# A change to a kernel

A Trainium2 kernel in raw Bass. Each change is traced through the code before it is run; then its result is given, and at the end why.

## The inputs

From the reference program:

~~~python
kernel_name = 'mk_rec_standalone_d1_rec_r8_a6f00c'
_drawn_inputs = setup_inputs
def setup_inputs(seed: int=0):
    np.random.seed(seed)
    _w = jnp.asarray
    def _rec_inputs():
        import jax
        import jax.numpy as jnp
        _rk = jax.random.key(seed)
        r_sequence_ids = jax.random.randint(jax.random.fold_in(_rk, 1), (1024, 200), 35, 109962, jnp.int32)
        return r_sequence_ids
    r_sequence_ids = _rec_inputs()
    def _L0_rec_setup():
        import jax, jax.numpy as jnp
        import numpy as np
        N_ITEMS = 12500
        HIDDEN = 512
        BATCH = 64
        SEQ = 200
        key = jax.random.key(seed)
        k1, k2, k3 = jax.random.split(key, 3)
        sequence_ids = jax.random.randint(k1, (BATCH, SEQ), 0, 13750, dtype=jnp.int64 if jax.config.jax_enable_x64 else jnp.int32)
        emb_table = jax.random.normal(k2, (N_ITEMS, HIDDEN), dtype=jnp.float32) * 0.02
        proj_w = jax.random.normal(k3, (HIDDEN, N_ITEMS), dtype=jnp.float32) * 0.02
        proj_b = jnp.zeros((N_ITEMS,), dtype=jnp.float32)
        return {'sequence_ids': sequence_ids, 'emb_table': emb_table, 'proj_w': proj_w, 'proj_b': proj_b}
    _L0_rec_all = _L0_rec_setup()
    _L0_rec_in = {k: v for k, v in _L0_rec_all.items() if k in ('emb_table', 'proj_w', 'proj_b')}
    del _L0_rec_all
    return {'r_sequence_ids': r_sequence_ids, 'L0_rec_emb_table': _L0_rec_in['emb_table'], 'L0_rec_proj_w': _L0_rec_in['proj_w'], 'L0_rec_proj_b': _L0_rec_in['proj_b']}
def setup_inputs(seed=0):
    import zlib
    import numpy as np
    out = dict(_drawn_inputs(seed))
    spreads = {'L0_rec_proj_b': (0.0, 0.1)}
    factors = {'L0_rec_emb_table': 2.918, 'L0_rec_proj_w': 2.914}
    for name, (base, spread) in spreads.items():
        noise = np.random.default_rng([zlib.crc32(name.encode()), seed]).standard_normal(out[name].shape)
        drawn = base * np.exp(spread * noise) if base else spread * noise
        out[name] = jnp.asarray(drawn.astype(out[name].dtype))
    for name, factor in factors.items():
        out[name] = (out[name] * factor).astype(out[name].dtype)
    return out
~~~

## The kernel

This version passes the check below. Parts that the changes do not touch are left out, as marked.

~~~python
import concourse.bass as bass
from concourse import mybir
from contextlib import ExitStack
def mean_embedding_projection(nc, ids, table, proj, bias, out, FAST=26,
                              JOIN=(0, 10, 14, 17, 20, 22, 24, 26)):
    F32, F32R, BF16 = mybir.dt.float32, mybir.dt.float32r, mybir.dt.bfloat16
    I32, U32 = mybir.dt.int32, mybir.dt.uint32
    ALU, ACT, AX = mybir.AluOpType, mybir.ActivationFunctionType, mybir.AxisListType
    P = 128
    USERS, SEQ = ids.shape
    ITEMS, HID = table.shape
    TILES = USERS // P
    K = HID // P
    TOP = 8
    BW = 500
    NB = ITEMS // BW
    BACK = 1
    TURNS = TOP // BACK
    ROUNDS = 5
    SORTED = ROUNDS * TOP
    REST = SORTED - FAST
    REST_AT = 14
    LISTED = -(-FAST // TOP) * TOP
    RAW, SPLIT, BIAS, ROWS, PLACED, BANKS = 2, 5, 4, 12, 2, 6
    CH = 2
    ON_PE, DIAGS = ((0, FAST), (18, FAST), (24, FAST)), 4
    RAW_MORE, MORE_LOADS = 2, 16
    ACT_TILES, BOTH_TILES = 1, 5
    PART_AT = (0, 32, 64)
    BIAS_ROWS = PART_AT[-1] + NB
    COLS = FAST * TILES
    GROUP, STAGE = 1, 11
    AGAIN = LISTED - FAST
    MORE = -(-(SEQ - FAST) // TOP)
    KEY_OPS = 4
    SORT_OPS = KEY_OPS + 2 * ROUNDS
    SORT_NEXT, SELECT_NEXT = (1, 5, 9, 13, 17), 19
    TURN_AHEAD, MEAN_AHEAD, REST_AHEAD, SUM_AHEAD = 1, 3, 3, 3
    RAW_AT = TILES * (SEQ + -(-(SEQ - FAST) // TOP))
    VALUES, PLACE, TOTALS, BEFORE = P, P + REST, 2 * P, 2 * P + 2 * TILES
    assert NB * BW == ITEMS and FAST % CH == 0 and ROWS % CH == 0 and STAGE * GROUP * BW >= TILES * SEQ
    assert len(SORT_NEXT) == ROUNDS and PLACE < TOTALS
    assert NB <= PART_AT[1] and BIAS_ROWS <= P
    start = [max(0, q - (SPLIT - 1)) if t else 0 for t, q in enumerate(JOIN)]
    LOADS = start[-1] + NB
    steps = []
    for q in range(LOADS):
        for t in range(1, TILES):
            if JOIN[t] == q:
                steps += [(x, t, 1) for x in range(start[t], q)]
# ... lines 51 to 53 left out
    UNITS = len(units)
# ... lines 55 to 57 left out
    joined = [min(r for r, (_, x) in enumerate(units) if x == t) for t in range(TILES)]
    stores, at = [], 0
    for q, first, n in steps:
# ... lines 61 to 69 left out
    by_pe = [j in pe_columns[t] for t in range(TILES) for j in range(FAST)]
# ... lines 71 to 73 left out
    GATHER_LEAD = 5
    LATE_LOAD, REST_FIRST_AT = 7, 18
    def column_due(c):
        t, j = divmod(c, FAST)
        if by_pe[c]:
            return joined[t] - 2
        begin, end = joined[t - 1] - 2 if t > 1 else 0, joined[t] - SUM_AHEAD
        return begin + (end - begin) * j // (dve_last[t] - FAST * t)
    ONCE = RAW + RAW_MORE
    raw_slot = [q if q <= ONCE else (q - 1) % ONCE if q < MORE_LOADS else q % RAW for q in range(LOADS)]
    raw_turn = [sum(raw_slot[x] == raw_slot[q] for x in range(q + 1)) for q in range(LOADS)]
    raw_last = [max((x for x in range(q) if raw_slot[x] == raw_slot[q]), default=None) for q in range(LOADS)]
    assert MORE_LOADS < JOIN[TILES // 2] and RAW_AT + BW <= (STAGE - K) * BW
    split_due = [None] * SPLIT + [min(last_unit[q - SPLIT] + 1, first_unit[q] - 1) for q in range(SPLIT, LOADS)]
    w_view = proj.rearrange("(k p) n -> p k n", p=P)
    out_view = out.rearrange("(m p) n -> p m n", p=P)
    ids_view = ids.rearrange("(m p) s -> p m s", p=P)
    bias_view = bias.rearrange("(b n) -> b n", n=BW)
    ctx = ExitStack()
    with ctx:
        def sb(name, shape, dt):
            return ctx.enter_context(nc.sbuf_tensor(name, shape, dt))
        def sem(name):
            return ctx.enter_context(nc.semaphore(name))
        ids_sb = sb("ids_sb", [P, TILES, SEQ], I32)
        shift = sb("shift", [P, SEQ], F32)
        key = sb("key", [P, SEQ], F32)
        top = sb("top", [P, TILES, SORTED], F32)
        index = sb("index", [P, TILES, SORTED], U32)
        count = sb("count", [P, TILES], F32)
# ... lines 104 to 115 left out
        before = sb("before", [P, TILES], F32)
# ... lines 117 to 125 left out
        bias_parts = sb("bias_parts", [BIAS_ROWS, BW], BF16)
        pick = sb("pick", [BIAS_ROWS, NB], BF16)
        placed = sb("placed", [P, PLACED, P], F32)
        rank = sb("rank", [P, 1], F32)
        chosen = sb("chosen", [P, REST], F32)
        value = sb("value", [P, 1], F32)
        rest_index = sb("rest_index", [P, TILES], U32)
        rest_rows = sb("rest_rows", [P, HID], F32)
        rest_mean = sb("rest_mean", [P, HID], F32)
        rows = sb("rows", [P, ROWS, HID], F32)
        mean = sb("mean", [P, HID], F32)
        ident = sb("ident", [P, P], F32)
        with ExitStack() as over_means:
            raw_more = []
            for part in ("hi", "lo"):
                over_means.enter_context(nc.sbuf_tensor(f"before_raw_{part}", [P, TILES // 2, K * P], F32))
                raw_more.append(over_means.enter_context(nc.sbuf_tensor(f"raw_at_{part}", [P, K, BW], F32)))
                over_means.enter_context(nc.sbuf_tensor(f"behind_raw_{part}", [P, TILES // 2 * K * P - K * BW], F32))
        mean_hi = sb("mean_hi", [P, TILES, K * P], F32R)
        mean_lo = sb("mean_lo", [P, TILES, K * P], F32R)
        fb_key = sb("fb_key", [P, SEQ + AGAIN], F32)
        fb_top = sb("fb_top", [P, TOP], F32)
        fb_index = sb("fb_index", [P, TOP], U32)
        fb_rows = sb("fb_rows", [P, BACK, HID], F32)
        w_raw = sb("w_raw", [P, RAW, K, BW], F32)
        with ExitStack() as over_halves:
            last_halves = []
            for part in ("hi", "lo"):
                over_halves.enter_context(nc.sbuf_tensor(f"before_diags_{part}", [P, SPLIT - 1, K, BW], F32))
                last_halves.append(over_halves.enter_context(nc.sbuf_tensor(f"diags_at_{part}", [P, K * BW], F32)))
        w_hi = sb("w_hi", [P, SPLIT, K, BW], F32R)
        w_lo = sb("w_lo", [P, SPLIT, K, BW], F32R)
        bias_sb = sb("bias_sb", [P, BIAS, BW], F32)
        stage = sb("stage", [P, STAGE, GROUP, BW], F32)
        slot_row = diag[:, 0].bitcast(I32)
        first_diags = [half[:, P * i:P * (i + 1)] for half in last_halves for i in range(K * BW // P)]
        start_area = stage[:].rearrange("p g m n -> p (g m n)")
        valid = start_area[:, 0:TILES * SEQ].rearrange("p (t s) -> p t s", t=TILES)
        over = start_area[:, TILES * SEQ:TILES * (SEQ + MORE)].rearrange("p (t r) -> p t r", t=TILES)
        raw_once = start_area[:, (STAGE - K) * BW:].rearrange("p (k n) -> p k n", k=K)
        bias_raw = start_area[0:BIAS_ROWS, RAW_AT:RAW_AT + BW]
        acc = ctx.enter_context(nc.psum_tensor("acc", [P, BANKS, 512], F32))
        turned = ctx.enter_context(nc.psum_tensor("turned", [P, K * P], F32))
        sums = ctx.enter_context(nc.psum_tensor("sums", [P, HID], F32))
        overs = sums[0:1]
        first_list = acc[:, BANKS - 1]
        s_ids0 = sem("first_ids_loaded")
        s_ids = sem("ids_loaded")
# ... lines 174 to 194 left out
        s_added = sem("columns_added_by_tensor")
        s_summed = sem("columns_summed")
        s_cleared = sem("sums_cleared")
        s_mean = sem("means_ready")
        s_turned = sem("means_turned")
        s_mean_hi = sem("mean_hi_ready")
        s_mean_lo = sem("mean_lo_ready")
# ... lines 202 to 211 left out
        s_moved_by_act = sem("banks_freed_by_act")
        s_moved_by_dve = sem("banks_freed_by_dve")
        s_masks = sem("masks_ready")
        s_diag = sem("diagonals_ready")
        s_bias_zero = sem("bias_rows_zeroed")
        s_bias_raw = sem("bias_rows_loaded")
        s_bias_hi = sem("bias_high_ready")
        s_bias_parts = sem("bias_split_steps")
        s_pick = sem("pick_steps")
        s_stored = [sem(f"stored{i}") for i in range(STAGE)]
        block = ctx.enter_context(nc.Block())
        def further(engine, t):
            return engine.value_load(need[0:1, t + TILES:t + TILES + 1], min_val=0, max_val=MORE)
        def further_before(engine, t):
            return engine.value_load(need[0:1, t:t + 1], min_val=0, max_val=MORE * TILES)
        def wait_moved(engine, r):
            engine.wait_ge(s_moved_by_act if by_act[r] else s_moved_by_dve, nth_moved[r] + 1)
        def wait_used(engine, c):
            engine.wait_ge(s_added if by_pe[c] else s_summed, nth[c] + 1)
        def raw(q):
            if raw_slot[q] == ONCE:
                return raw_once
            return w_raw[:, raw_slot[q]] if raw_slot[q] < RAW else raw_more[raw_slot[q] - RAW][:]
        def diagonal_of(c):
            return first_diags[c] if c < FAST else diag[:, nth[c] % DIAGS]
        def list_of(t):
            return turned if t else first_list
        @block.sync
        def _(sp):
            def load_w(q):
                if raw_last[q] is not None:
                    sp.wait_ge(s_w_lo, raw_last[q] + 1)
                sp.dma_start(raw(q), w_view[:, :, bass.ts(q % NB, BW)]).then_inc(s_raw[raw_slot[q]], 16)
            def load_bias(i):
                if i >= BIAS:
                    wait_moved(sp, late_last[i - BIAS])
                sp.dma_start(bias_sb[:, i % BIAS], bias_view[late[i] % NB:late[i] % NB + 1].to_broadcast([P, BW])).then_inc(
                    s_bias[i % BIAS], 16)
            def store(g):
                r, q, first, n = stores[g]
                wait_moved(sp, r + n - 1)
                sp.dma_start(out_view[:, first:first + n, bass.ts(q % NB, BW)],
                             stage[:, g % STAGE, 0:n]).then_inc(s_stored[g % STAGE], 16)
            sp.dma_start(ids_sb[:, 0], ids_view[:, 0]).then_inc(s_ids0, 16)
            sp.dma_start(ids_sb[:, 1:], ids_view[:, 1:]).then_inc(s_ids, 16)
            for q in range(RAW):
                load_w(q)
            sp.wait_ge(s_bias_zero, 1)
            for at in PART_AT:
                sp.dma_start(bias_raw[at:at + NB], bias_view).then_inc(s_bias_raw, 16)
            first_loads = [q for q in range(LOADS) if raw_last[q] is None or raw_last[q] < SPLIT]
            for q in first_loads[RAW:]:
                if q == LATE_LOAD:
                    sp.wait_ge(s_rows[(FAST - 1) % ROWS], 16 * ((FAST - 1) // ROWS + 1))
                load_w(q)
                if q == ONCE:
                    for i in range(BIAS):
                        load_bias(i)
            sp.wait_ge(s_bias_parts, 3)
            for r in range(UNITS):
                for g in range(len(stores)):
                    if stores[g][0] + stores[g][3] - 1 == r:
                        store(g)
                for q in range(len(first_loads), LOADS):
                    if split_due[raw_last[q]] == r:
                        load_w(q)
                for i in range(BIAS, len(late)):
                    if r == late_last[i - BIAS]:
                        load_bias(i)
            for i in range(STAGE):
                sp.wait_ge(s_stored[i], 16 * len(range(i, len(stores), STAGE)))
        @block.gpsimd
        def _(pool):
            def alone():
                pool.sem_inc(s_pool_passed, 1)
            pool.memset(ident[:], 0.0).then_inc(s_ident, 1)
            pool.wait_ge(s_ident, 1)
            pool.affine_select(out=ident[:], in_=ident[:], compare_op=ALU.not_equal, fill=1.0, base=0,
                               pattern=[[-1, P]], channel_multiplier=1).then_inc(s_ident, 1)
            pool.iota(limit[:], pattern=[[TOP, MORE]], base=FAST, channel_multiplier=0).then_inc(s_ident, 1)
            pool.iota(slot_row, pattern=[[1, P]], base=0, channel_multiplier=0).then_inc(s_ident, 1)
            pool.iota(slot_col[:], pattern=[[1, 1]], base=0, channel_multiplier=1).then_inc(s_ident, 1)
            pool.memset(ones_b[:], 1.0).then_inc(s_ident, 1)
            pool.wait_ge(s_ident, 6)
            pool.affine_select(out=earlier[:], in_=ones_b[:], compare_op=ALU.is_ge, fill=0.0, base=-1,
                               pattern=[[1, P]], channel_multiplier=-1).then_inc(s_ident, 1)
            def gather(dst, column):
                return pool.indirect_dma_start(
                    out=dst, out_offset=None, in_=table,
                    in_offset=bass.IndirectOffsetOnAxis(ap=column, axis=0),
                    bounds_check=ITEMS - 1, oob_is_err=False)
            for t in range(TILES):
                for j in range(FAST):
                    c = FAST * t + j
                    if j == REST_AT:
                        pool.wait_ge(s_rest_index, t + 1)
                        if t:
                            pool.wait_ge(s_rest, t)
                        else:
                            pool.wait_ge(s_rest_zeroed, 1)
                        alone()
                        gather(rest_rows[:], rest_index[:, t:t + 1]).then_inc(s_rest_rows, 16)
                    if j % TOP == 0:
                        pool.wait_ge(s_index, ROUNDS * t + j // TOP + 1)
                    if c % CH == 0:
                        if c < ROWS:
                            pool.wait_ge(s_zeroed, c // CH + 1)
                        else:
                            wait_used(pool, c - ROWS + CH - 1)
                        if t > 1 and column_due(c) > GATHER_LEAD:
                            wait_moved(pool, column_due(c) - GATHER_LEAD - 1)
                        alone()
                    elif j % TOP == 0:
                        alone()
                    gather(rows[:, c % ROWS], index[:, t, j:j + 1]).then_inc(s_rows[c % ROWS], 16)
                pool.wait_ge(s_need, 1)
                rounds = further(pool, t)
                with pool.If(rounds > 0):
                    rounds_before = further_before(pool, t)
                    with pool.Fori(0, rounds) as r:
                        for turn in range(TURNS):
                            pool.wait_ge(s_fb_go, TURNS * (rounds_before + r) + (turn + 1))
                            alone()
                            for c in range(BACK):
                                gather(fb_rows[:, c], fb_index[:, BACK * turn + c:BACK * turn + c + 1]).then_inc(
                                    s_fb_rows, 16)
        @block.scalar
        def _(act):
            def clear(g):
                nc.scalar.activation(rows[:, CH * g:CH * (g + 1)].rearrange("p c d -> p (c d)"),
                                     zero[:, 0:1].to_broadcast([P, CH * HID]), ACT.Copy).then_inc(s_zeroed, 1)
            def diagonal(c):
                if nth[c] >= len(pe_columns[0]) + DIAGS:
                    act.wait_ge(s_added, nth[c] - DIAGS + 1)
                t, j = divmod(c, FAST)
                nc.scalar.activation(diagonal_of(c), ident[:], ACT.Copy, scale=mask[:, t, j:j + 1]).then_inc(s_diag, 1)
            def move_out(r):
                g = max(x for x in range(len(stores)) if stores[x][0] <= r)
                if r == stores[g][0] and g >= STAGE:
                    act.wait_ge(s_stored[g % STAGE], 16 * (g // STAGE))
                act.wait_ge(s_product, r + 1)
                nc.scalar.activation(stage[:, g % STAGE, r - stores[g][0]], acc[:, r % BANKS, 0:BW],
                                     ACT.Copy).then_inc(s_moved_by_act, 1)
            def w_high(q):
                if q >= SPLIT:
                    act.wait_ge(s_product, last_unit[q - SPLIT] + 1)
                if q == SPLIT - 1:
                    act.wait_ge(s_added, len(pe_columns[0]))
                act.wait_ge(s_raw[raw_slot[q]], 16 * raw_turn[q])
                nc.scalar.activation(w_hi[:, q % SPLIT], raw(q), ACT.Copy).then_inc(s_w_hi, 1)
            def mean_high(t):
                act.wait_ge(s_turned, t + 1)
                if t == TILES // 2:
                    act.wait_ge(s_w_lo, MORE_LOADS)
                nc.scalar.activation(mean_hi[:, t], turned[:], ACT.Copy).then_inc(s_mean_hi, 1)
            def place(t):
                act.wait_ge(s_rest_index, t + 1)
                nc.scalar.activation(placed[:, t % PLACED], list_of(t)[:, 0:P], ACT.Copy).then_inc(s_placed, 1)
            def rest_share(t):
                if t < len(ON_PE):
                    act.wait_ge(s_added, sum(len(x) for x in pe_columns[0:t + 1]))
                act.wait_ge(s_rest, t + 1)
                nc.scalar.activation(rest_mean[:], turned[:], ACT.Copy,
                                     scale=inv_count[:, t:t + 1]).then_inc(s_rest_mean, 1)
            act.wait_ge(s_const, 1)
            for g in range(ROWS // CH):
                clear(g)
            nc.scalar.activation(rest_rows[:], zero[:, 0:1].to_broadcast([P, HID]), ACT.Copy).then_inc(s_rest_zeroed, 1)
            w_high(0)
            act.wait_ge(s_masks, 2)
            for c in pe_columns[0][0:8]:
                diagonal(c)
            w_high(1)
            act.wait_ge(s_bias_raw, 16 * len(PART_AT))
            nc.scalar.activation(bias_parts[:], bias_raw, ACT.Copy).then_inc(s_bias_hi, 1)
            for c in pe_columns[0][8:]:
                diagonal(c)
# ... lines 389 to 393 left out
            for r in range(UNITS):
# ... lines 395 to 398 left out
                for t in range(1, TILES):
                    if r + (2 if t < len(ON_PE) else REST_AHEAD) == joined[t]:
                        rest_share(t)
                for c in range(FAST, COLS):
                    if by_pe[c] and column_due(c) == r + 1:
                        diagonal(c)
                for q in range(SPLIT, LOADS):
                    if split_due[q] == r:
                        w_high(q)
                if by_act[r]:
                    move_out(r)
        @block.vector
        def _(dve):
            def alone():
                dve.sem_inc(s_dve_passed, 1)
            def keys(dst, t, step, at):
                dve.tensor_scalar(shift[:], ids_sb[:, t], 0.0, float(ITEMS), ALU.is_lt, ALU.mult).then_inc(step, 1)
                dve.wait_ge(step, at + 1)
                dve.tensor_tensor(dst, shift[:], ids_sb[:, t], ALU.add).then_inc(step, 1)
                dve.wait_ge(step, at + 2)
                dve.tensor_scalar(dst, dst, 0.0, -1.0, ALU.max, ALU.mult).then_inc(step, 1)
                dve.wait_ge(step, at + 3)
                dve.tensor_scalar(dst, dst, float(ITEMS), 0.0, ALU.add, ALU.max).then_inc(step, 1)
                dve.wait_ge(step, at + 4)
            def sort(t, r):
                at = SORT_OPS * t
                if r == 0:
                    keys(key[:], t, s_sort, at)
                eight = top[:, t, TOP * r:TOP * (r + 1)]
                dve.max(eight, key[:]).then_inc(s_sort, 1)
                dve.wait_ge(s_sort, at + KEY_OPS + 2 * r + 1)
                dve.tensor_scalar(index[:, t, TOP * r:TOP * (r + 1)], eight, -1.0, float(ITEMS),
                                  ALU.mult, ALU.add).then_inc(s_index, 1)
                dve.match_replace(key[:], eight, key[:], -1.0).then_inc(s_sort, 1)
                dve.wait_ge(s_sort, at + KEY_OPS + 2 * r + 2)
            def add_further(t):
                rounds = further(dve, t)
                with dve.If(rounds > 0):
# ... lines 437 to 439 left out
                    for r in range(LISTED // TOP):
                        dve.max(fb_top[:], fb_key[:, 0:SEQ]).then_inc(s_fb[t], 1)
                        dve.wait_ge(s_fb[t], at + 2 * r + 1)
                        dve.match_replace(fb_key[:, 0:SEQ], fb_top[:], fb_key[:, 0:SEQ], -1.0).then_inc(s_fb[t], 1)
                        dve.wait_ge(s_fb[t], at + 2 * r + 2)
                    at += 2 * (LISTED // TOP) + 1
                    dve.tensor_copy(fb_key[:, SEQ:], fb_top[:, TOP - AGAIN:]).then_inc(s_fb[t], 1)
                    dve.wait_ge(s_fb[t], at)
                    per_round = TOP + 2
                    with dve.Fori(0, rounds) as r:
                        step = per_round * r + at
                        dve.max(fb_top[:], fb_key[:]).then_inc(s_fb[t], 1)
                        dve.wait_ge(s_fb[t], step + 1)
                        alone()
                        dve.match_replace(fb_key[:], fb_top[:], fb_key[:], -1.0).then_inc(s_fb[t], 1)
                        dve.tensor_scalar(fb_index[:], fb_top[:], -1.0, float(ITEMS), ALU.mult, ALU.add)
                        for turn in range(TURNS):
# ... lines 457 to 459 left out
                            for c in range(BACK):
                                dve.tensor_tensor(sums[:], sums[:], fb_rows[:, c], ALU.add).then_inc(s_fb[t], 1)
                                dve.wait_ge(s_fb[t], step + (2 + BACK * turn + c + 1))
                            alone()
            def add_column(c):
                t, j = divmod(c, FAST)
                dve.wait_ge(s_rows[c % ROWS], 16 * (c // ROWS + 1))
                if j == 0:
                    dve.wait_ge(s_mean, t)
                    dve.tensor_scalar(sums[:], rows[:, c % ROWS], mask[:, t, j:j + 1], None, ALU.mult).then_inc(s_summed, 1)
                else:
                    dve.wait_ge(s_summed, nth[c])
                    dve.scalar_tensor_tensor(sums[:], rows[:, c % ROWS], mask[:, t, j:j + 1], sums[:], ALU.mult,
                                             ALU.add).then_inc(s_summed, 1)
            def choose(t):
                if t:
                    dve.wait_ge(s_listed, t)
                dve.tensor_scalar(select[:], slots[:], through[:, t:t + 1], None, ALU.is_lt).then_inc(s_select, 1)
                dve.wait_ge(s_select, 2 * t + 1)
                dve.scalar_tensor_tensor(select[:], slots[:], before[:, t:t + 1], select[:], ALU.is_ge,
                                         ALU.mult).then_inc(s_select, 1)
            def fill_slots(t):
                dve.wait_ge(s_listed, t + 1)
                dve.tensor_scalar(rank[:], list_of(t)[:, PLACE:PLACE + 1], -1.0, own_slot[:], ALU.mult, ALU.add).then_inc(s_slot, 1)
                dve.wait_ge(s_slot, 3 * t + 1)
                dve.scalar_tensor_tensor(chosen[:], slots[:, 0:REST], rank[:], list_of(t)[:, VALUES:VALUES + REST],
                                         ALU.is_equal, ALU.mult).then_inc(s_slot, 1)
                dve.wait_ge(s_slot, 3 * t + 2)
                dve.tensor_reduce(value[:], chosen[:], AX.X, ALU.add).then_inc(s_slot, 1)
                dve.wait_ge(s_slot, 3 * t + 3)
                dve.tensor_scalar(rest_index[:, t:t + 1], value[:], -1.0, float(ITEMS),
                                  ALU.mult, ALU.add).then_inc(s_rest_index, 1)
            def sum_further(t):
                if t:
                    dve.wait_ge(s_summed, nth[dve_last[t]] + 1)
                else:
                    dve.memset(sums[:], 0.0).then_inc(s_cleared, 1)
                    dve.wait_ge(s_cleared, 1)
                add_further(t)
            def first_mean():
                dve.tensor_scalar(rest_mean[:], sums[:], inv_count[:, 0:1], None, ALU.mult).then_inc(s_further_mean, 1)
                dve.wait_ge(s_further_mean, 1)
                dve.wait_ge(s_rest, 1)
                dve.wait_ge(s_added, len(pe_columns[0]))
                dve.scalar_tensor_tensor(mean[:], turned[:], inv_count[:, 0:1], rest_mean[:], ALU.mult,
                                         ALU.add).then_inc(s_mean, 1)
            def mean_of(t):
                dve.wait_ge(s_turned, t)
                dve.wait_ge(s_rest_mean, t)
                dve.scalar_tensor_tensor(mean[:], sums[:], inv_count[:, t:t + 1], rest_mean[:], ALU.mult,
                                         ALU.add).then_inc(s_mean, 1)
            def mean_low(t):
                dve.wait_ge(s_mean_hi, t + 1)
                dve.tensor_tensor(mean_lo[:, t], turned[:], mean_hi[:, t].bitcast(F32), ALU.subtract).then_inc(
                    s_mean_lo, 1)
            def w_low(q):
                dve.wait_ge(s_w_hi, q + 1)
                half = K // 2
                dve.tensor_tensor(w_lo[:, q % SPLIT, 0:half], raw(q)[:, 0:half],
                                  w_hi[:, q % SPLIT, 0:half].bitcast(F32), ALU.subtract)
                dve.tensor_tensor(w_lo[:, q % SPLIT, half:], raw(q)[:, half:],
                                  w_hi[:, q % SPLIT, half:].bitcast(F32), ALU.subtract).then_inc(s_w_lo, 1)
            def move_out(r):
                q, _ = units[r]
                g = max(x for x in range(len(stores)) if stores[x][0] <= r)
                i = late.index(q)
                if r == late_first[i]:
                    dve.wait_ge(s_bias[i % BIAS], 16 * (i // BIAS + 1))
                if r == stores[g][0] and g >= STAGE:
                    dve.wait_ge(s_stored[g % STAGE], 16 * (g // STAGE))
                dve.wait_ge(s_product, r + 1)
                dve.tensor_tensor(stage[:, g % STAGE, r - stores[g][0]], acc[:, r % BANKS, 0:BW],
                                  bias_sb[:, i % BIAS], ALU.add).then_inc(s_moved_by_dve, 1)
            dve.memset(zero[:], 0.0).then_inc(s_const, 1)
            dve.memset(ones[:], 1.0).then_inc(s_const, 1)
# ... lines 535 to 538 left out
            dve.wait_ge(s_ids, 16)
            dve.tensor_scalar(valid, ids_sb[:], float(ITEMS), None, ALU.is_lt).then_inc(s_count, 1)
            dve.wait_ge(s_count, 1)
            dve.tensor_reduce(count[:], valid, AX.X, ALU.add).then_inc(s_count, 1)
            dve.wait_ge(s_count, 2)
            dve.tensor_scalar(many[:, 0:TILES], count[:], -float(FAST), 0.0, ALU.add, ALU.max).then_inc(s_count, 1)
            dve.tensor_scalar(many[:, TILES:], count[:], float(SORTED), None, ALU.is_gt).then_inc(s_count, 1)
            dve.tensor_scalar(count1[:], count[:], 1.0, None, ALU.max).then_inc(s_count, 1)
            dve.wait_ge(s_ident, 7)
            dve.tensor_tensor(over, count[:].rearrange("p (t o) -> p t o", o=1).to_broadcast([P, TILES, MORE]),
                              limit[:].rearrange("p (o r) -> p o r", o=1).to_broadcast([P, TILES, MORE]),
                              ALU.is_gt).then_inc(s_count, 1)
            dve.tensor_copy(slots[:], slot_row).then_inc(s_masks, 1)
            dve.wait_ge(s_masks, 1)
            dve.tensor_tensor(mask[:], count[:].rearrange("p (t o) -> p t o", o=1).to_broadcast([P, TILES, FAST]),
                              slots[:, 0:FAST].rearrange("p (o j) -> p o j", o=1).to_broadcast([P, TILES, FAST]),
                              ALU.is_gt).then_inc(s_masks, 1)
            dve.tensor_copy(own_slot[:], slot_col[:])
            dve.wait_ge(s_count, 5)
            dve.reciprocal(inv_count[:], count1[:]).then_inc(s_count, 1)
            dve.wait_ge(s_totals, 1)
            dve.tensor_scalar(misses[:], first_list[:, TOTALS + TILES:TOTALS + 2 * TILES], 0.5, None, ALU.is_lt).then_inc(s_count, 1)
            dve.wait_ge(s_count, 8)
            dve.scalar_tensor_tensor(fits[:], first_list[:, TOTALS:TOTALS + TILES], P + 0.5, misses[:], ALU.is_lt,
                                     ALU.mult).then_inc(s_count, 1)
            dve.wait_ge(s_count, 9)
            dve.tensor_tensor(rest[:], many[:, 0:TILES], fits[:], ALU.mult).then_inc(s_count, 1)
            dve.tensor_scalar(misses[:], fits[:], -1.0, 1.0, ALU.mult, ALU.add).then_inc(s_count, 1)
            dve.wait_ge(s_overs, 1)
            dve.tensor_scalar(hit[:].rearrange("o t r -> o (t r)"), overs[0:1, 0:TILES * MORE], 1.0, None,
# ... lines 569 to 571 left out
            dve.wait_ge(s_count, 13)
            dve.tensor_tensor(through[:], before[:], rest[:], ALU.add).then_inc(s_count, 1)
            dve.wait_ge(s_count, 14)
            choose(0)
# ... lines 576 to 578 left out
            low, lowest = (slice(at, at + NB) for at in PART_AT[1:])
            dve.tensor_tensor(pick[:], ident[0:BIAS_ROWS, 0:NB], ident[0:BIAS_ROWS, low], ALU.add).then_inc(s_pick, 1)
            dve.wait_ge(s_pick, 1)
            dve.tensor_tensor(pick[:], pick[:], ident[0:BIAS_ROWS, lowest], ALU.add).then_inc(s_pick, 1)
            dve.wait_ge(s_count, 15)
            dve.memset(rounds_f[:, 0:1], 0.0)
            for t in range(1, TILES):
                dve.tensor_reduce(rounds_f[:, t:t + 1], hit[:, 0:t].rearrange("o t r -> o (t r)"), AX.X, ALU.add)
            dve.tensor_reduce(rounds_f[:, TILES:], hit[:], AX.X, ALU.add).then_inc(s_count, 1)
            dve.wait_ge(s_count, 16)
            dve.tensor_copy(need[:], rounds_f[:]).then_inc(s_need, 1)
# ... lines 590 to 595 left out
            dve.tensor_tensor(bias_parts[low], bias_raw[low], bias_parts[low], ALU.subtract)
            dve.tensor_tensor(bias_raw[lowest], bias_raw[lowest], bias_parts[lowest], ALU.subtract).then_inc(s_bias_parts, 1)
            dve.wait_ge(s_bias_parts, 1)
            dve.tensor_copy(bias_parts[lowest], bias_raw[lowest]).then_inc(s_bias_parts, 1)
            dve.wait_ge(s_bias_parts, 2)
            dve.tensor_tensor(bias_parts[lowest], bias_raw[lowest], bias_parts[lowest], ALU.subtract).then_inc(
                s_bias_parts, 1)
            choose(1)
            w_low(2)
            sum_further(0)
            w_low(3)
            for r in range(ROUNDS):
                sort(2, r)
            first_mean()
            mean_low(0)
            for c in range(FAST, FAST + 4):
                add_column(c)
            fill_slots(1)
            w_low(4)
            for r in range(UNITS):
                if not by_act[r]:
                    move_out(r)
                if r and r in joined[:-1]:
                    fill_slots(joined.index(r) + 1)
                for q in range(SPLIT, LOADS):
                    if split_due[q] == r:
                        w_low(q)
                for t in range(1, len(ON_PE)):
                    if r + 2 == joined[t]:
                        mean_of(t)
# ... lines 626 to 641 left out
        def _(pe):
            def turn(t):
                pe.wait_ge(s_mean, t + 1)
                if t:
                    pe.wait_ge(s_mean_lo, t)
                for k in range(K):
                    last = nc.tensor.transpose(turned[:, k * P:(k + 1) * P], mean[:, k * P:(k + 1) * P], ident[:])
                last.then_inc(s_turned, 1)
            def list_rest(t):
                pe.wait_ge(s_select, 2 * t + 2)
                if t:
                    pe.wait_ge(s_mean_lo, t)
                place_in = list_of(t)
                nc.tensor.transpose(place_in[:, 0:P], select[:], ident[:])
                nc.tensor.matmul(place_in[:, VALUES:VALUES + REST], select[:], top[:, t, FAST:SORTED], start=True, stop=True)
                nc.tensor.matmul(place_in[:, PLACE:PLACE + 1], select[:], before[:, t:t + 1],
                                 start=True, stop=True).then_inc(s_listed, 1)
            def sum_rest(t):
                pe.wait_ge(s_placed, t + 1)
                pe.wait_ge(s_rest_rows, 16 * (t + 1))
                nc.tensor.matmul(turned[:], placed[:, t % PLACED], rest_rows[:], start=t > 0,
                                 stop=t >= len(ON_PE)).then_inc(s_rest, 1)
            def sum_column(c):
                t, j = divmod(c, FAST)
                pe.wait_ge(s_rows[c % ROWS], 16 * (c // ROWS + 1))
                pe.wait_ge(s_diag, nth[c] + 1)
                nc.tensor.matmul(turned[:], diagonal_of(c), rows[:, c % ROWS], start=j == 0,
                                 stop=j == FAST - 1).then_inc(s_added, 1)
            pe.wait_ge(s_count, 6)
            pe.wait_ge(s_const, 2)
            pe.wait_ge(s_ident, 7)
            nc.tensor.matmul(first_list[:, TOTALS:TOTALS + 2 * TILES], ones_b[:], many[:], start=True, stop=True).then_inc(s_totals, 1)
            nc.tensor.matmul(overs[0:1, 0:TILES * MORE], ones[:], start_area[:, TILES * SEQ:TILES * (SEQ + MORE)],
                             start=True, stop=True).then_inc(s_overs, 1)
            pe.wait_ge(s_count, 10)
            nc.tensor.matmul(first_list[:, BEFORE:BEFORE + TILES], earlier[:], rest[:], start=True, stop=True).then_inc(s_before, 1)
            pe.wait_ge(s_count, 14)
            list_rest(0)
            for c in pe_columns[0]:
# ... lines 681 to 683 left out
            turn(0)
            pe.wait_ge(s_bias_parts, 3)
            pe.wait_ge(s_pick, 2)
            for r in range(UNITS):
                for t in range(1, TILES):
                    if r == (column_due(FAST * t + ON_PE[t][0]) if t < len(ON_PE) else joined[t] - REST_AHEAD):
                        sum_rest(t)
                for c in range(FAST, COLS):
                    if by_pe[c] and column_due(c) == r:
                        sum_column(c)
                if r + TURN_AHEAD in joined[1:]:
                    turn(joined.index(r + TURN_AHEAD))
                q, t = units[r]
                if r == first_unit[q]:
                    pe.wait_ge(s_w_lo, q + 1)
                if r >= BANKS:
                    wait_moved(pe, r - BANKS)
                bank = acc[:, r % BANKS, 0:BW]
                if r == joined[t]:
                    pe.wait_ge(s_mean_hi, t + 1)
                for part in range(3):
                    if r == joined[t] and part == 2:
                        pe.wait_ge(s_mean_lo, t + 1)
                    for k in range(K):
                        hi, lo = (x[:, t, k * P:(k + 1) * P] for x in (mean_hi, mean_lo))
# ... lines 709 to 714 left out
                if by_act[r]:
                    last = nc.tensor.matmul(bank, pick[:, q % NB:q % NB + 1].to_broadcast([BIAS_ROWS, P]), bias_parts[:],
                                            start=False, stop=True)
                last.then_inc(s_product, 1)
_INS = ["r_sequence_ids", "L0_rec_emb_table", "L0_rec_proj_w", "L0_rec_proj_b"]
def kernel(**inputs):
# ... lines 721 to 726 left out
    for name in _INS:
        a = _np.ascontiguousarray(inputs[name])
        arrays[f"in_{name}_dram"] = a
        args.append(nc.dram_tensor(f"in_{name}_dram", a.shape, _mybir.dt.from_np(a.dtype), kind="ExternalInput").ap())
    shape = (arrays["in_r_sequence_ids_dram"].shape[0], arrays["in_L0_rec_proj_w_dram"].shape[1])
    args.append(nc.dram_tensor("out_0_dram", shape, _mybir.dt.float32, kind="ExternalOutput").ap())
# ... lines 733 to 736 left out
~~~

## The check

Each version is built for the chip and then run in the instruction-level simulator with its race detector on. The run must end, and the outputs must be finite and agree with the reference within bounds. A version can fail by a data race, a semaphore race, a deadlock, NaN or inf, wrong values, a read of memory that it has not written, or a refusal by the build. The simulator fills memory that was never written with NaN and refuses most reads of bytes that still belong to an earlier tile.

## Change 1, to the kernel above

~~~diff
--- before.py
+++ after.py
@@ -12,8 +12,12 @@
     TILES = USERS // P
     K = HID // P
     TOP = 8
-    BW = 500
+    BW = 512
     NB = ITEMS // BW
+    TAIL_FROM = NB * BW
+    TAIL = ITEMS - TAIL_FROM
+    PART = TAIL // 2
+    AT_ONCE = 512 // P
     BACK = 1
     TURNS = TOP // BACK
     ROUNDS = 5
@@ -29,7 +33,7 @@
     PART_AT = (0, 32, 64)
     BIAS_ROWS = PART_AT[-1] + NB
     COLS = FAST * TILES
-    GROUP, STAGE = 1, 11
+    GROUP, STAGE = 1, 10
     AGAIN = LISTED - FAST
     MORE = -(-(SEQ - FAST) // TOP)
     KEY_OPS = 4
@@ -38,7 +42,7 @@
     TURN_AHEAD, MEAN_AHEAD, REST_AHEAD, SUM_AHEAD = 1, 3, 3, 3
     RAW_AT = TILES * (SEQ + -(-(SEQ - FAST) // TOP))
     VALUES, PLACE, TOTALS, BEFORE = P, P + REST, 2 * P, 2 * P + 2 * TILES
-    assert NB * BW == ITEMS and FAST % CH == 0 and ROWS % CH == 0 and STAGE * GROUP * BW >= TILES * SEQ
+    assert PART * 2 == TAIL and PART <= P and TILES == 2 * AT_ONCE and FAST % CH == 0 and ROWS % CH == 0 and STAGE * GROUP * BW >= TILES * SEQ
     assert len(SORT_NEXT) == ROUNDS and PLACE < TOTALS
     assert NB <= PART_AT[1] and BIAS_ROWS <= P
     start = [max(0, q - (SPLIT - 1)) if t else 0 for t, q in enumerate(JOIN)]
@@ -85,10 +89,16 @@
     raw_last = [max((x for x in range(q) if raw_slot[x] == raw_slot[q]), default=None) for q in range(LOADS)]
     assert MORE_LOADS < JOIN[TILES // 2] and RAW_AT + BW <= (STAGE - K) * BW
     split_due = [None] * SPLIT + [min(last_unit[q - SPLIT] + 1, first_unit[q] - 1) for q in range(SPLIT, LOADS)]
+    tail_uses = (("products", 0), ("products", 1), ("turns", 0), ("turns", 1),
+                 ("products", 2), ("products", 3), ("turns", 2), ("turns", 3))
+    tail_due = [joined[-1] + at for at in (12, 14, 16, 17, 18, 20, 22, 23)]
+    TAIL_LOAD_DUE, TAIL_SPLIT_DUE = joined[-1] + 4, joined[-1] + 9
+    assert tail_due[-1] < UNITS
     w_view = proj.rearrange("(k p) n -> p k n", p=P)
     out_view = out.rearrange("(m p) n -> p m n", p=P)
     ids_view = ids.rearrange("(m p) s -> p m s", p=P)
-    bias_view = bias.rearrange("(b n) -> b n", n=BW)
+    bias_view = bias[0:TAIL_FROM].rearrange("(b n) -> b n", n=BW)
+    tail_bias_view = bias[TAIL_FROM:ITEMS].rearrange("(h p o) -> h p o", h=2, o=1)
     ctx = ExitStack()
     with ctx:
         def sb(name, shape, dt):
@@ -132,6 +142,15 @@
         rest_index = sb("rest_index", [P, TILES], U32)
         rest_rows = sb("rest_rows", [P, HID], F32)
         rest_mean = sb("rest_mean", [P, HID], F32)
+        tail_bias = sb("tail_bias", [P, 2], F32)
+        with ExitStack() as over_rows:
+            def over(name, shape, dt):
+                return over_rows.enter_context(nc.sbuf_tensor(name, shape, dt))
+            tail_raw = over("tail_raw", [P, K, TAIL], F32)
+            tail_hi = over("tail_hi", [P, K, TAIL], F32R)
+            tail_lo = over("tail_lo", [P, K, TAIL], F32R)
+            tail_items = over("tail_items", [P, 2, USERS], F32)
+            tail_stage = over("tail_stage", [P, AT_ONCE, TAIL], F32)
         rows = sb("rows", [P, ROWS, HID], F32)
         mean = sb("mean", [P, HID], F32)
         ident = sb("ident", [P, P], F32)
@@ -140,7 +159,6 @@
             for part in ("hi", "lo"):
                 over_means.enter_context(nc.sbuf_tensor(f"before_raw_{part}", [P, TILES // 2, K * P], F32))
                 raw_more.append(over_means.enter_context(nc.sbuf_tensor(f"raw_at_{part}", [P, K, BW], F32)))
-                over_means.enter_context(nc.sbuf_tensor(f"behind_raw_{part}", [P, TILES // 2 * K * P - K * BW], F32))
         mean_hi = sb("mean_hi", [P, TILES, K * P], F32R)
         mean_lo = sb("mean_lo", [P, TILES, K * P], F32R)
         fb_key = sb("fb_key", [P, SEQ + AGAIN], F32)
@@ -161,7 +179,7 @@
         first_diags = [half[:, P * i:P * (i + 1)] for half in last_halves for i in range(K * BW // P)]
         start_area = stage[:].rearrange("p g m n -> p (g m n)")
         valid = start_area[:, 0:TILES * SEQ].rearrange("p (t s) -> p t s", t=TILES)
-        over = start_area[:, TILES * SEQ:TILES * (SEQ + MORE)].rearrange("p (t r) -> p t r", t=TILES)
+        overrun = start_area[:, TILES * SEQ:TILES * (SEQ + MORE)].rearrange("p (t r) -> p t r", t=TILES)
         raw_once = start_area[:, (STAGE - K) * BW:].rearrange("p (k n) -> p k n", k=K)
         bias_raw = start_area[0:BIAS_ROWS, RAW_AT:RAW_AT + BW]
         acc = ctx.enter_context(nc.psum_tensor("acc", [P, BANKS, 512], F32))
@@ -218,6 +236,12 @@
         s_bias_hi = sem("bias_high_ready")
         s_bias_parts = sem("bias_split_steps")
         s_pick = sem("pick_steps")
+        s_tail_raw = sem("tail_loaded")
+        s_tail_hi = sem("tail_hi_ready")
+        s_tail_lo = sem("tail_lo_ready")
+        s_tail_done = sem("tail_bank_filled")
+        s_tail_freed = sem("tail_bank_freed")
+        s_tail_stored = sem("tail_stored")
         s_stored = [sem(f"stored{i}") for i in range(STAGE)]
         block = ctx.enter_context(nc.Block())
         def further(engine, t):
@@ -236,6 +260,8 @@
             return first_diags[c] if c < FAST else diag[:, nth[c] % DIAGS]
         def list_of(t):
             return turned if t else first_list
+        def tail_bank(u):
+            return sums if u % 2 else turned
         @block.sync
         def _(sp):
             def load_w(q):
@@ -252,6 +278,17 @@
                 wait_moved(sp, r + n - 1)
                 sp.dma_start(out_view[:, first:first + n, bass.ts(q % NB, BW)],
                              stage[:, g % STAGE, 0:n]).then_inc(s_stored[g % STAGE], 16)
+            def load_tail():
+                sp.wait_ge(s_summed, COLS - sum(by_pe))
+                sp.wait_ge(s_added, sum(by_pe))
+                sp.dma_start(tail_raw[:], w_view[:, :, TAIL_FROM:ITEMS]).then_inc(s_tail_raw, 16)
+                for h in range(2):
+                    sp.dma_start(tail_bias[0:PART, h:h + 1], tail_bias_view[h]).then_inc(s_tail_raw, 16)
+            def store_tail(u):
+                pair = tail_uses[u][1]
+                sp.wait_ge(s_tail_freed, u + 1)
+                sp.dma_start(out_view[:, 2 * pair:2 * pair + 2, TAIL_FROM:ITEMS],
+                             tail_stage[:, 2 * pair % AT_ONCE:2 * pair % AT_ONCE + 2]).then_inc(s_tail_stored, 16)
             sp.dma_start(ids_sb[:, 0], ids_view[:, 0]).then_inc(s_ids0, 16)
             sp.dma_start(ids_sb[:, 1:], ids_view[:, 1:]).then_inc(s_ids, 16)
             for q in range(RAW):
@@ -275,11 +312,17 @@
                 for q in range(len(first_loads), LOADS):
                     if split_due[raw_last[q]] == r:
                         load_w(q)
+                if r == TAIL_LOAD_DUE:
+                    load_tail()
+                for u in range(len(tail_uses)):
+                    if r == tail_due[u] and tail_uses[u][0] == "turns":
+                        store_tail(u)
                 for i in range(BIAS, len(late)):
                     if r == late_last[i - BIAS]:
                         load_bias(i)
             for i in range(STAGE):
                 sp.wait_ge(s_stored[i], 16 * len(range(i, len(stores), STAGE)))
+            sp.wait_ge(s_tail_stored, 16 * 4)
         @block.gpsimd
         def _(pool):
             def alone():
@@ -405,6 +448,9 @@
                 for q in range(SPLIT, LOADS):
                     if split_due[q] == r:
                         w_high(q)
+                if r == TAIL_SPLIT_DUE:
+                    act.wait_ge(s_tail_raw, 16 * 3)
+                    nc.scalar.activation(tail_hi[:], tail_raw[:], ACT.Copy).then_inc(s_tail_hi, 1)
                 if by_act[r]:
                     move_out(r)
         @block.vector
@@ -545,7 +591,7 @@
             dve.tensor_scalar(many[:, TILES:], count[:], float(SORTED), None, ALU.is_gt).then_inc(s_count, 1)
             dve.tensor_scalar(count1[:], count[:], 1.0, None, ALU.max).then_inc(s_count, 1)
             dve.wait_ge(s_ident, 7)
-            dve.tensor_tensor(over, count[:].rearrange("p (t o) -> p t o", o=1).to_broadcast([P, TILES, MORE]),
+            dve.tensor_tensor(overrun, count[:].rearrange("p (t o) -> p t o", o=1).to_broadcast([P, TILES, MORE]),
                               limit[:].rearrange("p (o r) -> p o r", o=1).to_broadcast([P, TILES, MORE]),
                               ALU.is_gt).then_inc(s_count, 1)
             dve.tensor_copy(slots[:], slot_row).then_inc(s_masks, 1)
@@ -612,7 +658,28 @@
                 add_column(c)
             fill_slots(1)
             w_low(4)
+            def tail_low():
+                dve.wait_ge(s_tail_hi, 1)
+                dve.tensor_tensor(tail_lo[:], tail_raw[:], tail_hi[:].bitcast(F32), ALU.subtract).then_inc(s_tail_lo, 1)
+            def free_tail(u):
+                kind, n = tail_uses[u]
+                dve.wait_ge(s_tail_done, u + 1)
+                if kind == "products":
+                    g, h = divmod(n, 2)
+                    dve.tensor_scalar(tail_items[0:PART, h, 512 * g:512 * (g + 1)], tail_bank(u)[0:PART],
+                                      tail_bias[0:PART, h:h + 1], None, ALU.add).then_inc(s_tail_freed, 1)
+                else:
+                    if n >= 2:
+                        dve.wait_ge(s_tail_stored, 16 * (n - 1))
+                    at = 2 * n % AT_ONCE
+                    dve.tensor_copy(tail_stage[:, at:at + 2].rearrange("p t n -> p (t n)"),
+                                    tail_bank(u)[:, 0:2 * TAIL]).then_inc(s_tail_freed, 1)
             for r in range(UNITS):
+                for u in range(len(tail_uses)):
+                    if tail_due[u] == r:
+                        free_tail(u)
+                if r == TAIL_SPLIT_DUE:
+                    tail_low()
                 if not by_act[r]:
                     move_out(r)
                 if r and r in joined[:-1]:
@@ -667,6 +734,32 @@
                 pe.wait_ge(s_diag, nth[c] + 1)
                 nc.tensor.matmul(turned[:], diagonal_of(c), rows[:, c % ROWS], start=j == 0,
                                  stop=j == FAST - 1).then_inc(s_added, 1)
+            def fill_tail(u):
+                kind, n = tail_uses[u]
+                if u == 0:
+                    pe.wait_ge(s_tail_lo, 1)
+                    pe.wait_ge(s_mean, TILES)
+                    pe.wait_ge(s_mean_hi, TILES)
+                    pe.wait_ge(s_mean_lo, TILES)
+                if u >= 2:
+                    pe.wait_ge(s_tail_freed, u - 1 if kind == "products" else max(u - 1, 2 * (n // 2) + n // 2 * 2 + 2))
+                if kind == "products":
+                    g, h = divmod(n, 2)
+                    bank = tail_bank(u)[0:PART].rearrange("p (t u) -> p t u", t=AT_ONCE)
+                    for part in range(3):
+                        for k in range(K):
+                            high, low = (x[:, k, PART * h:PART * (h + 1)] for x in (tail_hi, tail_lo))
+                            hi, lo = (x[:, AT_ONCE * g:AT_ONCE * (g + 1), k * P:(k + 1) * P] for x in (mean_hi, mean_lo))
+                            first, second = ((high, hi), (low, hi), (high, lo))[part]
+                            last = nc.tensor.matmul(bank, first, second, start=part + k == 0, stop=part == 2 and k == K - 1)
+                else:
+                    for m in range(2):
+                        for h in range(2):
+                            at = TAIL * m + PART * h
+                            t = 2 * n + m
+                            last = nc.tensor.transpose(tail_bank(u)[:, at:at + PART], tail_items[0:PART, h, P * t:P * (t + 1)],
+                                                       ident[0:PART, 0:PART])
+                last.then_inc(s_tail_done, 1)
             pe.wait_ge(s_count, 6)
             pe.wait_ge(s_const, 2)
             pe.wait_ge(s_ident, 7)
@@ -693,6 +786,9 @@
                         sum_column(c)
                 if r + TURN_AHEAD in joined[1:]:
                     turn(joined.index(r + TURN_AHEAD))
+                for u in range(len(tail_uses)):
+                    if tail_due[u] == r:
+                        fill_tail(u)
                 q, t = units[r]
                 if r == first_unit[q]:
                     pe.wait_ge(s_w_lo, q + 1)
~~~

### Trace

Step 1. Hunks in order.
- Constants: BW 500→512, so NB = 24, TAIL_FROM = 12288, TAIL = 212, PART = 106, AT_ONCE = 4. STAGE 11→10.
- Assert rewritten. `tail_uses`, `tail_due`, `TAIL_LOAD_DUE` and `TAIL_SPLIT_DUE` added. `bias_view` cut to 24 rows and `tail_bias_view` added.
- SBUF: `tail_bias`; five tail buffers laid over `rows`; `behind_raw_*` removed; `over` renamed `overrun`.
- Six semaphores, among them one `s_tail_stored`. `tail_bank(u)` alternates `turned` and `sums`.
- SP: `load_tail`, `store_tail`, and a final wait for 64.
- ACT: splits `tail_hi`. DVE: `tail_low`, `free_tail`. PE: `fill_tail`.

Step 2. Do the schedule numbers still hold? `start` = 0, 6, 10, 13, 16, 18, 20, 22, so LOADS = 22 + 24 = 46, and the units number 8·24 = 192 if each tile takes each block once. Units at loads up to 25 are 24+20+16+13+10+8+6 = 97, so `joined[-1]` = 97. `tail_due` is 109, 111, 113, 114, 115, 117, 119, 120; the load is due at 101 and the split at 106. All are below 192. Lines 51–53 and 55–57 are left out; these counts follow from `JOIN` and the printed part of the loop.

Step 3. Do the overlays fit? `rows` takes 12·512·4 = 24576 bytes. The tail buffers take 3·3392 + 8192 + 3392 = 21760 bytes, so they lie inside `rows`. `before_raw` is 8192 bytes and `raw_at` is now 4·512·4 = 8192, together 16384, exactly `mean_hi`; the removed filler would have been empty. Each half now gives 16 diagonals, 32 in all, against 26 needed.

Step 4. Does the shorter `stage` still keep the start data apart? `raw_once` is columns 3072–5119, slots 6–9. RAW_AT = 8·222 = 1776, and 1776+512 = 2288 ≤ 3072. Unit 6 is the first to write slot 6. Its product sits behind `pe.wait_ge(s_w_lo, q + 1)` with q = 6, so `w_low(4)`, the last reader of `raw_once`, comes earlier on DVE. Slots 3 and 4 hold the bias, whose split PE awaits before any unit.

Step 5. SBUF growth: `w_raw` +384, halves +1920, `bias_sb` +240, `bias_parts` +24, `tail_bias` +8, `pick` −2, `stage` −1520, in all +1054 bytes. Several small buffers are in left-out lines, so the total cannot be formed; growth is about 1 KiB.

Step 6. Can the tail load overwrite live rows? `load_tail` waits `s_summed` ≥ COLS − sum(by_pe) and `s_added` ≥ sum(by_pe), the full counts of both consumers, and each consumer had waited for its gather. The three DMAs share `s_tail_raw`, but ACT waits for 48, the total, so no partial count matters. ACT's `tail_hi` and DVE's `tail_lo` follow that wait. The bytes are ordered and written.

Step 7. Is there a cycle? SP reaches 101 after moves up to 101. ACT at 106 needs that load, and DVE at 106 needs `s_tail_hi`. PE at 109 needs `s_tail_lo`, and needs moved banks only up to 102 before it. DVE at 109 then waits `s_tail_done` ≥ 1, which PE issues ahead of unit 109. None of the tail's waits is for a later trip of another engine.

Step 8. Are `turned` and `sums` free for u = 0 and 1? `fill_tail(0)` waits 8 on each of `s_mean`, `s_mean_hi` and `s_mean_lo`. The last readers are `mean_of(7)` for `sums` and the mean split of tile 7 for `turned`. `fill_slots` stops with `joined[:-1]`. Later waits on `s_tail_freed`: u=2 needs 2, u=3 needs 2, u=4 needs 3, u=5 needs 4, u=6 needs max(5,6)=6, u=7 needs 6. Each covers the previous user u−2 of its bank, and each turn covers both products of its half.

Step 9. Shapes and values. The product bank is [106, 4, 128], one 2 KiB bank; stationary [128, 106], moving [128, 4, 128], both F32R and written as F32R. One group of 12 matmuls starts once and stops once. DVE writes `tail_items[0:106, h, 512g:…]` with one PSUM input. The transposes take [106, 128] with a 106×106 identity to [128, 106] at columns 0, 106, 212 and 318, ending at 424. For n = 2, t is 4 and 5, held in columns 512–767, which g = 1 wrote. The bias index is 106h + p, matching the weight columns. The values come out right.

Step 10. Reuse of `tail_stage`. `at = 2 * n % AT_ONCE` gives 0, 2, 0, 2. For n = 2 DVE runs `dve.wait_ge(s_tail_stored, 16 * (n - 1))`, which is ≥ 16, meant to say that store 0 is complete. Which increments can have arrived by then?

Store 0 (u=2) goes out after `s_tail_freed` ≥ 3, and store 1 (u=3) after ≥ 4. Both run `.then_inc(s_tail_stored, 16)` on the same semaphore. `store_tail` contains no wait on `s_tail_stored`, so store 1 is issued without store 0 being complete. DVE does `free_tail(3)` at trip 114 and `free_tail(6)` at trip 119, so store 1 may be in flight when DVE waits for 16.

Step 11. Could queue order close this? Both are DMAs issued from SP. The Trainium skill's DMA page says completion is not FIFO per issuing engine, that up to 16 engines add to the semaphore one by one, and that two DMAs in flight on one semaphore can let an intermediate wait pass early. So part of store 0's 16 and part of store 1's can make up the 16. Nothing else links DVE at u=6 to store 0: `s_tail_done` ≥ 7 comes from PE, whose waits rest on DVE's `s_tail_freed`, never on a store.

Step 12. The same for n = 3: the wait is 32, while store 2 (u=6) can be issued once `s_tail_freed` reaches 7, just before DVE comes to `free_tail(7)`. Three stores can feed that 32. The final `16 * 4` on SP is a total and is sound.

Is the pattern present in the printed passing code? `s_stored[i]` and `s_raw[slot]` are one per slot, with the next use held behind the previous, and `s_ids0` is kept apart from `s_ids`. `s_rest_rows` has one gather at a time, through `s_rest`. So the intermediate waits on a shared DMA semaphore are new here.

Step 13. Weighing. Shapes, overlays, bank handover and the wait graph close; the SBUF total is a small open doubt. The fault is `s_tail_stored`: waits for 16 and 32 that increments of different unordered stores can meet, with the overwrite of `tail_stage` as its consequence. The semaphore ambiguity arises at the wait, before the overwrite. The forecast is a report of a semaphore race at `free_tail(6)`.

Verdict before the run: it fails with a semaphore race (chance of passing: 10 in 100).

### Result

The version failed with a semaphore race.

~~~text
SemaphoreRace: DVE (I-5306) waits for semaphore $179 tail_stored >= 16, which can be met by SP (I-399) (incremented it to 16) and also by SP (I-403) (incremented it to 32): on hardware the wait may pass after either.
~~~

## Trying a fix

Step 10 found this fault: `free_tail(6)` is the DVE wait for `tail_stored >= 16`, and stores 0 and 1 are SP's I-399 and I-403, both able to meet it. Step 12's wait for 32 has the same slip. Each half of `tail_stage` needs its own semaphore.

~~~diff
--- before.py
+++ after.py
@@ -242,5 +242,5 @@
         s_tail_done = sem("tail_bank_filled")
         s_tail_freed = sem("tail_bank_freed")
-        s_tail_stored = sem("tail_stored")
+        s_tail_stored = [sem(f"tail_stored{i}") for i in range(2)]
         s_stored = [sem(f"stored{i}") for i in range(STAGE)]
         block = ctx.enter_context(nc.Block())
@@ -289,5 +289,5 @@
                 sp.wait_ge(s_tail_freed, u + 1)
                 sp.dma_start(out_view[:, 2 * pair:2 * pair + 2, TAIL_FROM:ITEMS],
-                             tail_stage[:, 2 * pair % AT_ONCE:2 * pair % AT_ONCE + 2]).then_inc(s_tail_stored, 16)
+                             tail_stage[:, 2 * pair % AT_ONCE:2 * pair % AT_ONCE + 2]).then_inc(s_tail_stored[pair % 2], 16)
             sp.dma_start(ids_sb[:, 0], ids_view[:, 0]).then_inc(s_ids0, 16)
             sp.dma_start(ids_sb[:, 1:], ids_view[:, 1:]).then_inc(s_ids, 16)
@@ -323,5 +323,6 @@
             for i in range(STAGE):
                 sp.wait_ge(s_stored[i], 16 * len(range(i, len(stores), STAGE)))
-            sp.wait_ge(s_tail_stored, 16 * 4)
+            for i in range(2):
+                sp.wait_ge(s_tail_stored[i], 16 * 2)
         @block.gpsimd
         def _(pool):
@@ -671,5 +672,5 @@
                 else:
                     if n >= 2:
-                        dve.wait_ge(s_tail_stored, 16 * (n - 1))
+                        dve.wait_ge(s_tail_stored[n % 2], 16)
                     at = 2 * n % AT_ONCE
                     dve.tensor_copy(tail_stage[:, at:at + 2].rearrange("p t n -> p (t n)"),
~~~

Stores 0 and 2 now count on one semaphore, stores 1 and 3 on the other. Store 2 waits for `s_tail_freed` >= 7, which DVE raises only after its wait for 16, so only store 0 can meet that wait; store 3 follows likewise through 8. The final waits for 32 are totals. One more semaphore is used, a small risk. A fault elsewhere in the tail that the first report hid remains the larger doubt. Chance of passing: 87 in 100.

The patched version passed the check.

The run confirms the cause and the cure: each half of `tail_stage` counts its own stores, and the next store on that semaphore is ordered after the DVE wait. The patched version was not run on a chip. Only the sharing of one semaphore is given up; stores from different halves of `tail_stage` may still overlap. The slip at the wait for 32 is mended by the same lines, though no run tested that wait alone.

## Why change 1 failed

The deciding rule is on the Trainium skill's DMA page: completion is not FIFO per issuing engine, and partial counts of two DMAs in flight can fill one wait. Where a `>=` wait counts DMAs, an increment that it does not count is safe only when ordered after the wait or after the counted increments. Before the change, `s_stored` had one semaphore per `stage` slot. With the one `s_tail_stored`, a chip could overwrite rows of `tail_stage` not yet stored; this was not run on a chip.

The trace in hindsight. Steps 10 and 11 decided it, by the reported cause.

Step 5 is false at "`bias_sb` +240" and "in all +1054 bytes": BIAS is 4, so the growth is 4·12·4 = 192 and the listed sum is 1006.

The patched version leaves those buffers alone and builds, so the SBUF doubt of step 5 is settled. Its simulated pass also bears out the overlays, bank handover and wait graph. Step 2 leaned on left-out lines and said so.

To carry over. When a change puts more than one DMA on a semaphore, check each intermediate wait on it: if a DMA that the wait does not count is ordered neither after the wait nor after the completion of those it counts, the count does not name which ones landed.
